# A change to a kernel

A Trainium2 kernel in raw Bass. Each change is traced through the code before it is run; then its result is given, and at the end why.

## The inputs

From the reference program:

~~~python
kernel_name = 'mk_flamingo_gated_d4_seqx_r8_67a261'
~~~

The reference program's inputs, by name, type and shape:

~~~text
x: float32 [8, 128, 128]
ctx_1024: float32 [8, 128, 128]
fside_BxSxS2_0: float32 [8, 128, 128]
mask_BxSxS2_ik1: int32 [8, 128, 128]
g_xattn: float32 [4]
g_ffn: float32 [4]
L0_xattn_igate_w: float32 [8, 384]
L0_xattn_igate_b: float32 [8]
L0_xattn_fgate_w: float32 [8, 384]
L0_xattn_fgate_b: float32 [8]
L0_xattn_ln_scale: float32 [128]
L0_ffn_Wr: float32 [8, 128]
L0_ffn_br: float32 [8]
L0_ffn_W1: float32 [8, 512, 128]
L0_ffn_b1: float32 [8, 512]
L0_ffn_W2: float32 [8, 128, 512]
L0_ffn_b2: float32 [8, 128]
L1_xattn_wq_w: float32 [128, 128]
L1_xattn_wq_b: float32 [128]
L1_xattn_wk_w: float32 [128, 128]
L1_xattn_wk_b: float32 [128]
L1_xattn_wv_w: float32 [128, 128]
L1_xattn_wv_b: float32 [128]
L1_xattn_dense_w: float32 [128, 128]
L1_xattn_dense_b: float32 [128]
L1_ffn_packed_weight: int32 [4096]
L1_ffn_weight_scale: float32 [1]
L1_ffn_bias: float32 [128]
L2_xattn_wq_k: float32 [128, 128]
L2_xattn_wq_b: float32 [128]
L2_xattn_wk_k: float32 [128, 128]
L2_xattn_wk_b: float32 [128]
L2_xattn_wv_k: float32 [128, 128]
L2_xattn_wv_b: float32 [128]
L2_xattn_wo_k: float32 [128, 128]
L2_xattn_wo_b: float32 [128]
L2_ffn_gate_w: float32 [64, 128]
L2_ffn_w_gate: float32 [64, 96, 128]
L2_ffn_w_up: float32 [64, 96, 128]
L2_ffn_w_down: float32 [64, 128, 96]
L3_xattn_wq: float32 [128, 128]
L3_xattn_wk: float32 [128, 128]
L3_xattn_wv: float32 [128, 128]
L3_xattn_wo: float32 [128, 128]
L3_xattn_rel_bias: float32 [32, 16]
L3_ffn_router_w: float32 [128, 8]
L3_ffn_gate_w: float32 [8, 128, 128]
L3_ffn_up_w: float32 [8, 128, 128]
L3_ffn_down_w: float32 [8, 128, 128]
L3_ffn_shared_gate_w: float32 [128, 256]
L3_ffn_shared_up_w: float32 [128, 256]
L3_ffn_shared_down_w: float32 [256, 128]
~~~

## The kernel

This version passes the check below. Parts that the changes do not touch are left out, as marked.

~~~python
from contextlib import ExitStack
import numpy as np
import concourse.bass as bass
from concourse import mybir
NB, S, D = 8, 128, 128
TOK = NB * S
HALF = TOK // 2
F0, E0 = 512, 8
F2, E2, K2 = 96, 64, 8
F3, E3 = 128, 8
H0, DH0 = 8, 16
NH, DH = 16, 8
CH0 = E0 * F0 // 128
# ... lines 14 to 16 left out
NBUCKET = 32
W_GATES = 0
W_R0 = 120
W_ATT = (128, 640, 1152)
# ... lines 21 to 30 left out
def gated_mix_program(nc, t, out):
    fp32, fp16, bf16 = mybir.dt.float32, mybir.dt.float16, mybir.dt.bfloat16
    i32, u32 = mybir.dt.int32, mybir.dt.uint32
    ALU, ACT, AX = mybir.AluOpType, mybir.ActivationFunctionType, mybir.AxisListType.X
    ctx = ExitStack()
    with ctx:
        def sb(name, shape, dt=fp32):
            return ctx.enter_context(nc.sbuf_tensor(name, shape, dt))
        sems = {}
        def sem(name):
            if name not in sems:
                sems[name] = ctx.enter_context(nc.semaphore(name))
            return sems[name]
# ... lines 44 to 51 left out
        XH, XL = sb("XH", [128, NB, S], fp16), sb("XL", [128, NB, S], fp16)
        CF = sb("CF", [128, NB, S])
        CHI, CLO = sb("CHI", [128, NB, S], fp16), sb("CLO", [128, NB, S], fp16)
        WF = sb("WF", [128, W_ALL])
        WH, WL = sb("WH", [128, W_ALL], fp16), sb("WL", [128, W_ALL], fp16)
        BF = sb("BF", [1, B_ALL])
        BH, BL = sb("BH", [1, B_ALL], fp16), sb("BL", [1, B_ALL], fp16)
        ONES = sb("ONES", [128, 128], fp16)
        EYE, EYEH = sb("EYE", [128, 128]), sb("EYEH", [128, 128], fp16)
        JM2 = sb("JM2", [128, 2, 128], fp16)
        FLIP = sb("FLIP", [128, 128], fp16)
# ... lines 63 to 72 left out
        B1 = sb("B1", [128, CH0])
        B2F, B2H, B2L = sb("B2F", [E0, D]), sb("B2H", [E0, D], fp16), sb("B2L", [E0, D], fp16)
        GPT = sb("GPT", [128, NB, S])
        NMA, NMB = sb("NMA", [128, NB, S], fp16), sb("NMB", [128, NB, S], fp16)
        DGH, DGL = sb("DGH", [128, 128], fp16), sb("DGL", [128, 128], fp16)
        IOTA = sb("IOTA", [128, 8])
        CW = sb("CW", [128, NB, 128], fp16)
        CT = sb("CT", [128, TOK], fp16)
        WRH, WRL = sb("WRH", [128, 8, 128], fp16), sb("WRL", [128, 8, 128], fp16)
# ... lines 82 to 84 left out
        ONE8 = sb("ONE8", [128, 4, 32])
        KONE = sb("KONE", [128, 2, 128], fp16)
        MB = sb("MB", [128, 2, 4, 128], fp16)
        MF = sb("MF", [128, 3, NH])
        QM = sb("QM", [128, 2, 4, S], fp16)
        REC = sb("REC", [128, 128])
        AT = sb("AT", [128, 2, S])
        ATH, ATL = sb("ATH", [128, 2, S], fp16), sb("ATL", [128, 2, S], fp16)
        RB = sb("RB", [NBUCKET, NH])
        OH = sb("OH", [NBUCKET, 2, 256])
        TV = sb("TV", [NH, 2, 256])
        UF, DF = sb("UF", [128, 2, 256]), sb("DF", [128, 2, 128])
# ... lines 97 to 102 stand in the diff
        SHARED = sb("SHARED", [128, 16896])
        def piece(at, n, dt=fp32, parts=128):
            view = SHARED[0:parts, at:at + (n if dt in (fp32, i32) else n // 2)]
            return view if dt == fp32 else view.bitcast(dt)
        PF, PG = (piece(at, 2048).rearrange("p (g n) -> p g n", g=4) for at in (0, 2048))
        TLO = piece(6144, 2048, fp16).rearrange("p (e n) -> p e n", e=4)
        KU, QU = (piece(at, 4 * TOK, fp16).rearrange("p (g b s) -> p g b s", g=4, b=NB) for at in (8192, 10240))
        TBF = (piece(2048, 2048), piece(4096, 2048))
        TBH, TBL = (piece(at, 4096, fp16).rearrange("p (i n) -> p i n", i=2) for at in (12288, 14336))
        IG, FG, EG, LF, CS, AG, MG, NG = (piece(TOK * i, TOK, parts=H0) for i in range(8))
        CTOK = piece(8192, 1024)
        HHID = piece(9216, 1024).rearrange("p (b d) -> p b d", b=NB)
# ... lines 115 to 117 left out
        AR = piece(11776, 2 * H0 * S, parts=40).rearrange("p (u n) -> p u n", u=2)
        NDEL = piece(13824, H0 * S, parts=H0)
        MI = piece(14848, 2 * NB * S, i32).rearrange("p (i n) -> p i n", i=2)
        CAUS = sb("CAUS", [128, 128])
        KSH, KSL = sb("KSH", [128, 2, S], fp16), sb("KSL", [128, 2, S], fp16)
        QSH, QSL = sb("QSH", [128, 2, 2, S], fp16), sb("QSL", [128, 2, 2, S], fp16)
        AM, DM, CM = (piece(at, 1024).rearrange("p (w n) -> p w n", w=2) for at in (10240, 14848, 15872))
        CMH, CML = sb("CMH", [128, 2, 2, 512], fp16), sb("CML", [128, 2, 2, 512], fp16)
        V17H, V17L = sb("V17H", [128, NB, H0, DH0 + 1], fp16), sb("V17L", [128, NB, H0, DH0 + 1], fp16)
        OA = sb("OA", [128, NB, H0, DH0 + 1])
        EN, NRM = sb("EN", [128, NB * H0]), sb("NRM", [128, NB * H0])
        LG, LE, LM, LK = (piece(at, NB * E2).rearrange("p (b e) -> p b e", b=NB) for at in (6144, 6656, 7168, 7680))
        M8 = sb("M8", [128, NB, 8])
        I8 = sb("I8", [128, NB, 8], u32)
        I8F = sb("I8F", [128, NB, 2])
        ZS = sb("ZS", [128, 4, NB])
# ... lines 134 to 139 stand in the diff
        AMX = sb("AMX", [128, 4, NB])
        XS = piece(2048, NB * D).rearrange("p (b d) -> p b d", b=NB)
        XQ, XQT = (piece(at, NB * D, fp16).rearrange("p (b d) -> p b d", b=NB) for at in (4096, 5120))
        def products(pe, dst, pairs, start=True, stop=True):
            for i, (l, r) in enumerate(pairs):
                last = pe.matmul(dst, l, r, start=start and i == 0, stop=stop and i == len(pairs) - 1)
            return last
        def settled(eng, name):
            eng.sem_inc(sem("settled_" + name), 1)
        def three(lh, ll, rh, rl):
            return [(lh, rh), (lh, rl), (ll, rh)]
        CONSTS = 8
        def sp_loads(sp):
            for name, dst, src in (
                ("x", X[:], t["x"]), ("eye", EYE[:], t["eye"]), ("wsmall", WF[:], t["wsmall"]), ("ctxt", CF[:], t["ctxt"]),
                ("gb", GB[:], t["gb"]), ("bqk", BQK[:], t["bqk"]), ("lom", LOM[:], t["lom"]), ("ctok", CTOK, t["ctok"]), ("ar", AR[:], t["ar"]), ("al", AL[:], t["al"]),
                ("ndel", NDEL[:], t["ndel"]), ("caus", CAUS[:], t["caus"]), ("jm2", JM2[:], t["jm2"]),
                ("brow", BF[:], t["brow"]), ("kone", KONE[:], t["kone"]), ("one8", ONE8[:], t["one8"]),
            ):
                sp.dma_start(dst, src).then_inc(sem("ld_" + name), 16)
        def act_loads(act):
# ... lines 161 to 167 stand in the diff
            act.wait_ge(sem("ld_gains"), 16)
            act.activation(G[:], GF[:], ACT.Tanh).then_inc(sem("gains_done"), 1)
        def pool_consts(pool):
            pool.memset(EPS[:], -0.5).then_inc(sem("consts"), 1)
            pool.memset(RST[:, 0, :], 1.0).then_inc(sem("consts"), 1)
            pool.memset(RST[:, 1, :], 0.0).then_inc(sem("consts"), 1)
            pool.wait_ge(sem("consts"), 3)
            pool.memset(RST[:, 0, 0:TOK:S], 0.0).then_inc(sem("consts"), 1)
            pool.memset(RST[:, 1, 0:TOK:S], -1e30).then_inc(sem("consts"), 1)
            pool.iota(IOTA[:], [[1, 8]], base=0, channel_multiplier=0,
                      allow_small_or_imprecise_dtypes=True).then_inc(sem("consts"), 1)
# ... lines 179 to 182 left out
        def split(dve, hi, lo, src, k):
            dve.tensor_copy(hi, src).then_inc(sem("split"), 1)
            dve.wait_ge(sem("split"), 2 * k + 1)
            dve.tensor_tensor(lo, src, hi, ALU.subtract).then_inc(sem("split"), 1)
        def dve_weights(dve):
# ... lines 188 to 190 left out
            for a in range(2):
                wq = WF[:, W_ATT[a]:W_ATT[a] + 128]
                dve.tensor_scalar(wq, wq, DH ** -0.5, None, ALU.mult).then_inc(sem("scaled"), 1)
                dve.tensor_scalar(BQK[:, a, 0, :], BQK[:, a, 0, :], DH ** -0.5, None, ALU.mult).then_inc(sem("scaled"), 1)
            dve.wait_ge(sem("scaled"), 4)
            for i in range(2):
                dve.tensor_scalar(LOB[:, :, i, :], BQK[:, :, i, :], LOM[:, i:i + 1], None, ALU.mult).then_inc(sem("lob"), 1)
# ... lines 198 to 205 left out
            split(dve, B2H[:], B2L[:], B2F[:], 3)
# ... lines 207 to 211 left out
        def dve_consts(dve):
            dve.wait_ge(sem("ld_eye"), 16)
            dve.tensor_copy(EYEH[:], EYE[:]).then_inc(sem("eyes"), 1)
            dve.tensor_scalar(DGH[:], EYE[:], MASK_HI, None, ALU.mult).then_inc(sem("eyes"), 1)
            dve.tensor_scalar(DGL[:], EYE[:], MASK_LO, None, ALU.mult).then_inc(sem("eyes"), 1)
            dve.wait_ge(sem("ld_masks"), 16)
            for i, m in enumerate((NMA, NMB)):
                dve.tensor_scalar(m[:].rearrange("p b s -> p (b s)"), MI[:, i, :], -MASK_UNIT, MASK_UNIT,
                                  ALU.mult, ALU.add).then_inc(sem("eyes"), 1)
            dve.wait_ge(sem("gains_done"), 1)
            dve.wait_ge(sem("ld_lns"), 16)
            dve.tensor_scalar(LSG[:], LNS[:], G[:, 0:1], None, ALU.mult).then_inc(sem("eyes"), 1)
            dve.wait_ge(sem("ld_fb1"), 16)
            dve.tensor_scalar(FB1G[:], FB1[:], G[:, 5:6], None, ALU.mult).then_inc(sem("eyes"), 1)
        def ln_stats(dve, k, b, s, src=X):
            dve.bn_stats(STAT[:, s, :], src[:, b, :]).then_inc(sem("ln_stat"), 1)
        def ln_mean(dve, k, b, s):
            dve.wait_ge(sem("ln_stat"), NB * k + b + 1)
            if not (isinstance(b, int) and s == b):
                dve.wait_ge(sem("ln_xn"), NB * k + b)
            dve.bn_aggr(MV[:, s, :], STAT[:, s, :]).then_inc(sem("ln_mv"), 1)
        def ln_rstd(pool, k, b, s):
            pool.wait_ge(sem("ln_mv"), NB * k + b + 1)
            pool.tensor_scalar(VE[:, s:s + 1], MV[:, s, 1:2], 1e-5, None, ALU.add).then_inc(sem("ln_var"), 1)
            pool.wait_ge(sem("ln_var"), NB * k + b + 1)
            pool.tensor_tensor(RSTD[:, s:s + 1], VE[:, s:s + 1], EPS[:], ALU.pow).then_inc(sem("ln_rstd"), 1)
        def ln_apply(dve, k, b, s, to, src=X):
            dve.wait_ge(sem("ln_rstd"), NB * k + b + 1)
            dve.tensor_scalar(XN[:, to, :], src[:, b, :], MV[:, s, 0:1], RSTD[:, s:s + 1],
                              ALU.subtract, ALU.mult).then_inc(sem("ln_xn"), 1)
        def norm_dve(dve, k, src=X):
            for b in range(NB):
                ln_stats(dve, k, b, b, src)
            for b in range(NB):
                ln_mean(dve, k, b, b)
            for b in range(NB):
                ln_apply(dve, k, b, b, b, src)
# ... lines 249 to 258 left out
        def turn_act(act, j):
            for i in range(2):
                act.wait_ge(sem("xt_turned"), NB * j + 4 * (i + 1))
                act.activation(XH[:, 4 * i:4 * i + 4, :].rearrange("p b s -> p (b s)"), bank(i), ACT.Copy)\
                    .then_inc(sem("xt_high"), 4)
        def turn_dve(dve, j):
            for i in range(2):
                dve.wait_ge(sem("xt_high"), NB * j + 4 * (i + 1))
                dve.tensor_tensor(XL[:, 4 * i:4 * i + 4, :].rearrange("p b s -> p (b s)"), bank(i),
                                  XH[:, 4 * i:4 * i + 4, :].rearrange("p b s -> p (b s)"),
                                  ALU.subtract).then_inc(sem("xt_low"), 4)
# ... lines 270 to 273 left out
        def turn_one_act(act, j, b):
            act.wait_ge(sem("xt_turned"), NB * j + b + 1)
            act.activation(XH[:, b, :], bank(5)[:, 0:128], ACT.Copy).then_inc(sem("xt_high"), 1)
        def turn_one_dve(dve, j, b):
            dve.wait_ge(sem("xt_high"), NB * j + b + 1)
            dve.tensor_tensor(XL[:, b, :], bank(5)[:, 0:128], XH[:, b, :], ALU.subtract).then_inc(sem("xt_low"), 1)
# ... lines 280 to 283 left out
        def gates_pe(pe):
            pe.wait_ge(sem("split"), 4)
            for i in range(2):
                pairs = []
                for c, (rh, rl) in ((1, (CHh, CLh)), (2, (CHh, CLh)), (0, (XHh, XLh))):
                    w = slice(W_GATES + 40 * c, W_GATES + 40 * c + 40)
                    pairs += three(WH[:, w], WL[:, w], rh[i], rl[i])
                products(pe, bank(6 + i)[0:40, :], pairs[:6], stop=False)
                pe.wait_ge(sem("xt_low"), 4 * i + 4)
                products(pe, bank(6 + i)[0:40, :], pairs[6:], start=False).then_inc(sem("gates"), 1)
        def gates_act(act):
            act.wait_ge(sem("gates"), 2)
            act.wait_ge(sem("ld_gb"), 16)
            act.activation(IG, bank(6, 2)[0:H0, :], ACT.Identity, bias=GB[0:H0, :]).then_inc(sem("g_biased"), 1)
            act.activation(FG, bank(6, 2)[32:32 + H0, :], ACT.Identity, bias=GB[32:32 + H0, :])\
# ... lines 299 to 302 left out
            act.activation(EG, EG, ACT.Ln, bias=1.0).then_inc(sem("g_exp"), 1)
            act.wait_ge(sem("n_turned"), NB)
            act.activation(EN[:], bank(5)[:, 0:NB * H0], ACT.Exp, scale=-1.0).then_inc(sem("n_exp"), 1)
        def gates_dve(dve):
            dve.wait_ge(sem("g_biased"), 2)
            dve.wait_ge(sem("consts"), CONSTS)
            dve.scalar_tensor_tensor(EG, FG, -1.0, FG, ALU.mult, ALU.min).then_inc(sem("g_negabs"), 1)
            dve.wait_ge(sem("g_exp"), 2)
            dve.scalar_tensor_tensor(LF, FG, 0.0, EG, ALU.min, ALU.subtract).then_inc(sem("g_rows"), 1)
            dve.wait_ge(sem("g_rows"), 1)
            dve.tensor_tensor_scan(CS, RST[:, 0, :], LF, 0.0, ALU.mult, ALU.add).then_inc(sem("g_rows"), 1)
            dve.wait_ge(sem("g_rows"), 2)
            dve.tensor_tensor(AG, IG, CS, ALU.subtract).then_inc(sem("g_rows"), 1)
            dve.wait_ge(sem("g_rows"), 3)
            dve.tensor_tensor_scan(MG, RST[:, 1, :], AG, -1e30, ALU.add, ALU.max).then_inc(sem("g_rows"), 1)
            dve.wait_ge(sem("g_rows"), 4)
            dve.tensor_tensor(NG, CS, MG, ALU.add).then_inc(sem("g_rows"), 1)
# ... lines 320 to 326 left out
        def mlstm_pool(pool, b, u, first=False):
# ... lines 328 to 331 left out
            pool.tensor_tensor(QSH[:, u], over(XH[:, b, :], 2), JM2[:], ALU.mult).then_inc(sem("m_prep"), 1)
            pool.tensor_tensor(QSL[:, u], over(XL[:, b, :], 2), JM2[:], ALU.mult).then_inc(sem("m_prep"), 1)
            pool.tensor_tensor(AR[0:H0, u, :].rearrange("p (h s) -> p h s", h=H0), over(row(MG, b), H0),
                               NDEL[:].rearrange("p (h s) -> p h s", h=H0), ALU.mult).then_inc(sem("m_prep"), 1)
        def mlstm_pe(pe, b, u, first=False):
            pe.wait_ge(sem("m_prep"), 5 * b + 5)
            pe.wait_ge(sem("m_al"), b + 1)
            for w in range(2):
                if not first:
                    pe.wait_ge(sem("m_c"), 2 * b + w - 1)
                for g in (2 * w, 2 * w + 1):
                    r = slice(32 * g, 32 * g + 32)
                    last = products(pe, bank(6 * w + g % 2)[:, 0:256],
                                    three(KSH[r, u, :], KSL[r, u, :],
# ... lines 346 to 352 left out
        def mlstm_pv(pe, b, u, first=False):
            for w in range(2):
# ... lines 355 to 357 left out
                for h in range(4 * w, 4 * w + 4):
                    p = slice(128 * (h % 4), 128 * (h % 4) + 128)
                    last = products(pe, bank(4)[:, 17 * h:17 * h + 17],
# ... lines 361 to 363 left out
        def mlstm_al(act, b, u, first=False):
            if not first:
                act.wait_ge(sem("m_arg"), 2 * b - 2)
            act.activation(AL[32:32 + H0, u, :], row(AG, b), ACT.Copy).then_inc(sem("m_al"), 1)
        def mlstm_act(act, b, u, first=False):
# ... lines 369 to 371 left out
            for w in range(2):
# ... lines 373 to 375 left out
                act.activation(CMH[:, u, w, :], CM[:, w, :], ACT.Copy).then_inc(sem("m_hi"), 1)
        def mlstm_out(act, b):
            act.wait_ge(sem("m_pv"), b + 1)
            act.activation(OA[:, b].rearrange("p h d -> p (h d)"), bank(4)[:, 0:136], ACT.Copy)\
                .then_inc(sem("m_out"), 1)
        def mlstm_dve(dve, b, u, first=False):
# ... lines 382 to 386 left out
            for w in range(2):
# ... lines 388 to 391 left out
                dve.tensor_tensor(CM[:, w, :].rearrange("p (g n) -> p g n", g=2),
                                  bank(6 * w, 2).rearrange("p (g n) -> p g n", g=2)[:, :, 0:256],
                                  DM[:, w, :].rearrange("p (g n) -> p g n", g=2), ALU.mult).then_inc(sem("m_c"), 1)
            for w in range(2):
                dve.wait_ge(sem("m_hi"), 2 * b + w + 1)
                dve.tensor_tensor(CML[:, u, w, :], CM[:, w, :], CMH[:, u, w, :], ALU.subtract)\
                    .then_inc(sem("m_lo"), 1)
        def mlstm_finish_dve(dve):
# ... lines 400 to 402 left out
            dve.scalar_tensor_tensor(NRM[:], sums[:, :, DH0], -1.0, sums[:, :, DH0], ALU.mult, ALU.max)\
# ... lines 404 to 407 left out
            dve.tensor_scalar(NRM[:], NRM[:], 1e-6, None, ALU.add).then_inc(sem("m_fin"), 1)
# ... lines 409 to 411 left out
            dve.tensor_tensor(HHID.rearrange("p b (h d) -> p (b h) d", h=H0), sums[:, :, 0:DH0], along(EN[:], DH0),
                              ALU.mult).then_inc(sem("m_fin"), 1)
# ... lines 414 to 416 left out
            dve.tensor_tensor(HHID, XN[:], over(LSG[:], NB), ALU.mult).then_inc(sem("m_fin"), 1)
            dve.wait_ge(sem("m_fin"), 6)
            dve.tensor_tensor(X[:], X[:], HHID, ALU.add).then_inc(sem("m_fin"), 1)
            dve.wait_ge(sem("m_fin"), 7)
        ROUTES = ((E0, W_R0), (E2, W_R2), (E3, W_R3))
        R_EXP = (None, 1 + 2 * NB + 2, 1 + 2 * NB + 1)
        def route_pe(pe, m):
# ... lines 424 to 428 left out
            for b in range(NB):
# ... lines 430 to 432 left out
                last = products(pe, logits[:, b, :], pairs)
            last.then_inc(sem("r_logits"), 1)
            pe.wait_ge(sem("r_weights"), m + 1)
            turned = bank(3).bitcast(fp16)
# ... lines 437 to 439 left out
        def route_act(act, m):
# ... lines 441 to 445 left out
            act.activation(CT[:], bank(3).bitcast(fp16), ACT.Copy).then_inc(sem("r_ct"), 1)
        def route_dve(dve, m):
# ... lines 448 to 450 left out
            def step(ins, wait=True):
                steps[0] += 1
                ins.then_inc(sem(f"r{m}_step"), 1)
                if wait:
                    dve.wait_ge(sem(f"r{m}_step"), steps[0])
            dve.wait_ge(sem("r_logits"), m + 1)
            lg, lm, le, lk = LG[:, :, 0:E], LM[:, :, 0:E], LE[:, :, 0:E], LK[:, :, 0:E]
            step(dve.tensor_copy(lg, logits))
            for b in range(NB):
                step(dve.max(M8[:, b, :], LG[:, b, 0:E]), b == NB - 1)
            if m == 1:
                for b in range(NB):
                    step(dve.match_replace(LM[:, b, 0:E], M8[:, b, :], LG[:, b, 0:E], -3e38), b == NB - 1)
                step(dve.tensor_tensor(lk, lm, lg, ALU.not_equal))
                step(dve.tensor_tensor(lm, lg, along(M8[:, :, 0], E), ALU.subtract))
                assert steps[0] == R_EXP[m]
                dve.wait_ge(sem("r_exp"), m)
                step(dve.tensor_reduce(ZS[:, 0, :], le, AX, ALU.add))
                step(dve.tensor_tensor(le, le, lk, ALU.mult))
                step(dve.tensor_reduce(ZS[:, 1, :], le, AX, ALU.add))
                step(dve.scalar_tensor_tensor(ZS[:, 2, :], ZS[:, 0, :], 1e-20, ZS[:, 1, :], ALU.mult, ALU.add))
                step(dve.reciprocal(ZS[:, 3, :], ZS[:, 2, :]))
                step(dve.tensor_tensor(le, le, along(ZS[:, 3, :], E), ALU.mult))
                step(dve.tensor_copy(CW[:, :, 0:E], le))
                dve.tensor_tensor(CW[:, :, E:2 * E], le, CW[:, :, 0:E], ALU.subtract).then_inc(sem("r_weights"), 1)
                return
            for b in range(NB):
                step(dve.max_index(I8[:, b, :], M8[:, b, :], LG[:, b, 0:E]), b == NB - 1)
            if m == 2:
                step(dve.tensor_tensor(lm, lg, along(M8[:, :, 0], E), ALU.subtract))
                assert steps[0] == R_EXP[m]
            step(dve.tensor_copy(I8F[:], I8[:, :, 0:2]))
# ... lines 483 to 486 left out
            step(dve.tensor_tensor(lk, over(IOTA[:], NB), along(I8F[:, :, 0], E), ALU.is_equal))
            step(dve.tensor_tensor(lg, over(IOTA[:], NB), along(I8F[:, :, 1], E), ALU.is_equal))
            step(dve.tensor_tensor(lk, lk, lg, ALU.add))
            dve.wait_ge(sem("r_exp"), m)
            step(dve.tensor_reduce(ZS[:, 0, :], le, AX, ALU.add))
            step(dve.reciprocal(ZS[:, 1, :], ZS[:, 0, :]))
            step(dve.tensor_tensor(le, le, along(ZS[:, 1, :], E), ALU.mult))
            step(dve.tensor_tensor(le, le, lk, ALU.mult))
            step(dve.memset(CW[:, :, E:E + 1], 1.0))
            step(dve.tensor_copy(CW[:, :, 0:E], le))
            dve.tensor_tensor(CW[:, :, 16:16 + E], le, CW[:, :, 0:E], ALU.subtract).then_inc(sem("r_weights"), 1)
        MOE = (dict(n=CH0, at=0, gat=0, gated=False), dict(n=CH2, at=CH0, gat=0, gated=True),
               dict(n=CH3, at=CH0 + CH2, gat=CH2, gated=True))
        def moe_sp(sp, m, c, u, first=False):
            M = MOE[m]
            a = M["at"] + c
            n = 256 if M["gated"] else 128
            if not first:
                sp.wait_ge(sem("e_up_ready"), 2 * a - 2)
            settled(sp, "sp")
            sp.dma_start(UF[:, u, 0:n], t[f"up{m}"][c]).then_inc(sem(f"e_up_in{u}"), 16)
            if not first:
# ... lines 509 to 523 stand in the diff
            pool.wait_ge(sem("e_up_ready"), 2 * a + 1)
            pool.tensor_tensor(UL[:, u, 0:n], UF[:, u, 0:n], UH[:, u, 0:n], ALU.subtract)\
                .then_inc(sem("e_up_ready"), 1)
        def moe_pool_down(pool, m, c, u, h, first=False):
            M = MOE[m]
            a = M["at"] + c
            if not first:
                pool.wait_ge(sem("e_down"), 2 * a - 2)
            pool.wait_ge(sem(f"e_down_in{u}"), 16 * (M["at"] // 2 + 1) + 16 * h)
            settled(pool, "pool")
            pool.tensor_copy(DNH[:, u, :], DF[:, u, :]).then_inc(sem("e_down_ready"), 1)
            pool.wait_ge(sem("e_down_ready"), 2 * a + 1)
            pool.tensor_tensor(DNL[:, u, :], DF[:, u, :], DNH[:, u, :], ALU.subtract)\
                .then_inc(sem("e_down_ready"), 1)
        def moe_pe_up(pe, m, c, u, h, hf, first=False):
            M = MOE[m]
# ... lines 540 to 546 stand in the diff
            if M["gated"]:
                if not (isinstance(ga, int) and ga == 0):
# ... lines 549 to 601 stand in the diff
            step(1, 1, 0)
# ... lines 603 to 608 stand in the diff
            def step(c, u, h):
                fresh = m == 0 and isinstance(c, int)
                moe_pool_up(pool, m, c, u, h, first=fresh)
                moe_pool_down(pool, m, c, u, h, first=fresh)
            chunks(pool, m, step)
        def moe_pe(pe, m):
            n = MOE[m]["n"]
            pe.wait_ge(sem("r_ct"), m + 1)
# ... lines 617 to 633 stand in the diff
                if b % 4 == 3:
                    last.then_inc(sem("y_turned"), 1)
# ... lines 636 to 662 stand in the diff
                xs = X[:, 4 * i:4 * i + 4, :].rearrange("p b d -> p (b d)")
                dve.scalar_tensor_tensor(xs, bank(i), G[:, g:g + 1], xs, ALU.mult, ALU.add).then_inc(sem("x_moe"), 1)
            dve.wait_ge(sem("x_moe"), 2 * (m + 1))
        ATT = (dict(nm=1, masks=3, at=0), dict(nm=3, masks=4, at=3 * NB), dict(nm=1, masks=3, at=7 * NB))
        PROJ = 18
        def proj_steps(a, which):
            jobs = [("v", i, 0) for i in range(2)] + [(c, i, g) for c in "kq" for i in range(2) for g in range(4)]
            for e, (c, i, g) in enumerate(jobs):
                if c in which:
                    yield PROJ * a + e, bank((2, 3, 6, 7)[e % 4]), c, i, g
        def fourfold(dve, a):
            for dst, src in ((WRH, WH), (WRL, WL)):
                src = src[:, W_ATT[a]:W_ATT[a] + 256].rearrange("p (x d) -> p x d", d=DH)
                dve.tensor_copy(dst[:].rearrange("p w (j c d) -> p (w j) c d", j=4, c=4),
                                src.unsqueeze(2).to_broadcast([128, 32, 4, DH])).then_inc(sem("fourfold"), 1)
        def proj_pe(pe, a, which):
            pe.wait_ge(sem("fourfold"), 2 * a + 2)
            for e, dst, c, i, g in proj_steps(a, which):
# ... lines 681 to 684 left out
                if c == "v":
                    v, o = slice(W_ATT[a] + 256, W_ATT[a] + 384), B_ATT[min(a, 1)] + 256
                    for b in range(4 * i, 4 * i + 4):
                        pairs = three(CHI[:, b, :], CLO[:, b, :], WH[:, v], WL[:, v])
                        if a < 2:
                            pairs += [(ONES[0:1, :], w[:, o:o + 128]) for w in (BH, BL)]
                        last = products(pe, dst[:, 128 * (b % 4):128 * (b % 4) + 128], pairs)
                else:
                    w = 4 * "qk".index(c) + g
                    rh, rl = (XHh[i], XLh[i]) if c == "q" else (CHh[i], CLh[i])
                    last = products(pe, dst, three(WRH[:, w], WRL[:, w], rh, rl))
                last.then_inc(sem("p_done"), 1)
        def proj_act(act, a, which):
            for e, bk, c, i, g in proj_steps(a, which):
                act.wait_ge(sem("p_done"), e + 1)
                if c == "v":
                    if a == 0 and i == 0:
                        act.wait_ge(sem("consts32"), 2)
                    dst = bass.AP(V32[:].tensor, V32[:, 4 * i, 0, 0:1].offset,
                                  [V32[:].ap[0], [4 * 32, 16], [32 + DH, 4], [1, DH]])
                    act.activation(dst, bk.rearrange("p (x j d) -> p x j d", j=4, d=DH), ACT.Copy).then_inc(sem("p_lo"), 1)
                else:
# ... lines 707 to 709 left out
                    act.activation(TLO[:, e % 4, :], bk, ACT.Identity, bias=LOB[:, a, k, g:g + 1],
                                   scale=LOM[:, k:k + 1]).then_inc(sem("p_hi"), 1)
        def proj_dve(dve, a, which):
            for e, bk, c, i, g in proj_steps(a, which):
# ... lines 714 to 717 left out
                dve.scalar_tensor_tensor(dst, bk, BQK[:, a, "qk".index(c), g:g + 1], TLO[:, e % 4, :], ALU.add, ALU.subtract)\
                    .then_inc(sem("p_lo"), 1)
        def att_rows(pe, a, b, u, j):
# ... lines 721 to 729 left out
            if a == 1:
                last = products(pe, bank(j % 2), [(d[:], over(NMA[:, b, :], 4)) for d in (DGH, DGL)], start=False)
            if a == 2:
                last = products(pe, bank(j % 2), [(FLIP[:], biased(TBH[:, 0], j))], start=False)
# ... lines 734 to 736 left out
        def att_max(dve, a, b, u, j):
            n = NB * a + b
            dve.wait_ge(sem("a_rows"), 4 * n + j + 1)
            src = bank(j % 2).rearrange("p (g s) -> p g s", g=4)
            dst = MF[:, 0, 4 * j:4 * j + 4] if a == 1 else MB[:, u, :, 32 * j + 24]
            dve.tensor_reduce(dst, src, AX, ALU.max, negate=True).then_inc(sem("a_max"), 1)
        def att_max_split(dve, a, b, u):
# ... lines 744 to 749 left out
            dve.tensor_scalar(mb[:, :, :, 24], mf[0], 1.0 / MAX_UNITS[0], None, ALU.mult).then_inc(sem("a_msplit"), 1)
            dve.wait_ge(sem("a_msplit"), s(1))
            dve.scalar_tensor_tensor(mf[1], mb[:, :, :, 24], -MAX_UNITS[0], mf[0], ALU.mult, ALU.add).then_inc(sem("a_msplit"), 1)
            dve.wait_ge(sem("a_msplit"), s(2))
            dve.tensor_scalar(mb[:, :, :, 25], mf[1], 1.0 / MAX_UNITS[1], None, ALU.mult).then_inc(sem("a_msplit"), 1)
            dve.wait_ge(sem("a_msplit"), s(3))
            dve.scalar_tensor_tensor(mf[2], mb[:, :, :, 25], -MAX_UNITS[1], mf[1], ALU.mult, ALU.add).then_inc(sem("a_msplit"), 1)
            dve.wait_ge(sem("a_msplit"), s(4))
            dve.tensor_copy(mb[:, :, :, 26], mf[2]).then_inc(sem("a_msplit"), 1)
        def att_max_pe(pe, a, b, u):
# ... lines 760 to 768 left out
            for g in range(4):
                last = pe.transpose(bank(6).bitcast(fp16)[:, 128 * g:128 * g + 128], MB[:, u, g, :], EYEH[:])
            last.then_inc(sem("a_mt"), 1)
        def att_max_act(act, a, b, u):
# ... lines 773 to 776 left out
            act.activation(QM[:, u].rearrange("p g s -> p (g s)"), bank(6).bitcast(fp16)[:, 0:512], ACT.Copy)\
                .then_inc(sem("a_qm"), 1)
        def att_cols(pe, a, b, u, j):
# ... lines 780 to 791 left out
            if a == 2:
                pairs += [(FLIP[:], biased(tb[:, 1], j)) for tb in (TBH, TBL)]
            products(pe, dst, pairs, start=False).then_inc(sem("a_cols"), 1)
# ... lines 795 to 800 left out
        def att_group(pool, b, j):
            pool.wait_ge(sem("a_exp"), 4 * (NB + b) + j + 1)
            pool.tensor_tensor(PG[:, j, :].rearrange("p (g s) -> p g s", g=4),
                               PF[:, j, :].rearrange("p (g s) -> p g s", g=4), over(GPT[:, b, :], 4), ALU.mult)\
                .then_inc(sem("a_group"), 1)
        def att_pv(pe, a, b, u, j):
# ... lines 807 to 817 left out
            src = PG if a == 1 else PF
            for g in range(4):
                last = pe.matmul(bank(4)[32 * g:32 * g + 32, 0:128], V32[:, b, 4 * g + j, :], src[:, j, 128 * g:128 * g + 128],
                                 start=False, stop=j == 3, skip_group_check=True)
            last.then_inc(sem("a_pv"), 1)
        def att_norm(dve, a, b, u):
# ... lines 824 to 827 left out
            dve.tensor_tensor(AT[:, u, :], bank(4)[:, 0:128], REC[:], ALU.mult).then_inc(sem("a_norm"), 1)
        def att_high(act, a, b, u):
            n = NB * a + b
            act.wait_ge(sem("a_norm"), n + 1)
            act.activation(ATH[:, u, :], AT[:, u, :], ACT.Copy).then_inc(sem("a_at_hi"), 1)
        def att_low(dve, a, b, u):
            n = NB * a + b
            dve.wait_ge(sem("a_at_hi"), n + 1)
            dve.tensor_tensor(ATL[:, u, :], AT[:, u, :], ATH[:, u, :], ALU.subtract).then_inc(sem("a_at_lo"), 1)
        def att_out(pe, a, b, u):
# ... lines 838 to 840 left out
            pairs = three(ATH[:, u, :], ATL[:, u, :], WH[:, o], WL[:, o])
# ... lines 842 to 844 left out
            products(pe, bank(7)[:, 0:128], pairs).then_inc(sem("a_out"), 1)
        def att_x(dve, a, b, u):
            n = NB * a + b
            dve.wait_ge(sem("a_out"), n + 1)
            dve.scalar_tensor_tensor(X[:, b, :], bank(7)[:, 0:128], G[:, a + 1:a + 2], X[:, b, :], ALU.mult, ALU.add)\
# ... lines 850 to 965 left out
        def t5_act(act):
            act.wait_ge(sem("t5_values"), 1)
            act.activation(TV[:].rearrange("h i n -> h (i n)"), bank(3)[0:NH, :], ACT.Copy).then_inc(sem("t5_values"), 1)
        def t5_sp(sp):
            sp.wait_ge(sem("t5_values"), 2)
            sp.dma_start(t["t5"], TV[:]).then_inc(sem("t5_out"), 16)
            sp.wait_ge(sem("t5_out"), 16)
            sp.wait_ge(sem("x_moe"), 2)
# ... lines 974 to 977 left out
        def t5_dve(dve):
# ... lines 979 to 982 left out
            dve.tensor_tensor(TBL[:, 1, :], TBF[1], TBH[:, 1, :], ALU.subtract).then_inc(sem("t5_split"), 1)
        def quant_dve(dve):
# ... lines 985 to 999 left out
            dve.tensor_scalar(AMX[:, 3, :], AMX[:, 2, :], 127.0, None, ALU.mult).then_inc(sem("q_step"), 1)
            dve.wait_ge(sem("q_step"), 9)
            dve.tensor_tensor(XS[:], XN[:], along(AMX[:, 3, :], D), ALU.mult).then_inc(sem("q_step"), 1)
            dve.reciprocal(AMX[:, 0, :], AMX[:, 3, :]).then_inc(sem("q_step"), 1)
            dve.wait_ge(sem("q_step"), 11)
            dve.tensor_scalar(XS[:], XS[:], ROUND, ROUND, ALU.add, ALU.subtract).then_inc(sem("q_step"), 1)
# ... lines 1006 to 1011 left out
            for i in range(2):
                dve.wait_ge(sem("q_product"), i + 1)
                dve.tensor_tensor(XS[:, 4 * i:4 * i + 4, :], bank(4 + i).rearrange("p (b d) -> p b d", b=4),
                                  along(AMX[:, 1, 4 * i:4 * i + 4], D), ALU.mult).then_inc(sem("q_step"), 1)
            dve.wait_ge(sem("q_step"), 15)
            dve.tensor_tensor(X[:], X[:], XS[:], ALU.add).then_inc(sem("x_quant"), 1)
            dve.wait_ge(sem("x_quant"), 1)
            dve.tensor_tensor(X[:], X[:], over(FB1G[:], NB), ALU.add).then_inc(sem("x_quant"), 1)
# ... lines 1020 to 1039 left out
        def _(sp):
            sp_loads(sp)
            moe_loads(sp, 0)
            t5_sp(sp)
            moe_loads(sp, 1)
            moe_loads(sp, 2)
            sp.wait_ge(sem("x_moe"), 6)
            sp.dma_start(out, X[:]).then_inc(sem("stored"), 16)
            sp.wait_ge(sem("stored"), 16)
        @block.gpsimd
        def _(pool):
# ... lines 1051 to 1058 left out
            with pool.Fori(1, NB // 2) as i:
# ... lines 1060 to 1076 left out
        def _(act):
# ... lines 1078 to 1087 left out
            with act.Fori(1, NB // 2 - 1) as i:
# ... lines 1089 to 1122 left out
        def _(dve):
# ... lines 1124 to 1131 left out
            with dve.Fori(0, NB // 2 - 1) as i:
# ... lines 1133 to 1161 left out
        def _(pe):
# ... lines 1163 to 1168 left out
            with pe.Fori(1, NB // 2) as i:
# ... lines 1170 to 1205 left out
def _layout(i):
    f32, f16 = np.float32, np.float16
# ... lines 1208 to 1214 left out
    r["masks"] = np.stack([m.transpose(1, 0, 2).reshape(S, -1), m.transpose(2, 0, 1).reshape(S, -1)], axis=1)
# ... lines 1216 to 1218 left out
    blank = np.zeros((D, 24), f32)
# ... lines 1220 to 1227 left out
    r["wsmall"] = np.concatenate(packed, axis=1)
    r["brow"] = np.concatenate([a[f"L1_xattn_{w}_b"] for w in ("wq", "wk", "wv", "dense")]
                               + [a[f"L2_xattn_{w}_b"] for w in ("wq", "wk", "wv", "wo")] + [a["L0_ffn_br"]])[None, :]
    bqk = np.zeros((4, 4, DH, 3, 2, 4), f32)
# ... lines 1232 to 1235 left out
    r["gb"] = np.concatenate([a["L0_xattn_igate_b"], np.zeros(24, f32), a["L0_xattn_fgate_b"]])[:, None]
    r["b1"] = a["L0_ffn_b1"].reshape(CH0, 128).T
    r["b2"] = a["L0_ffn_b2"]
    r["rel"] = a["L3_xattn_rel_bias"]
    r["packed"] = a["L1_ffn_packed_weight"].reshape(32, 128).T
    r["wscale"] = np.broadcast_to(a["L1_ffn_weight_scale"], (128, 1))
    r["up0"] = a["L0_ffn_W1"].reshape(CH0, 128, D).transpose(0, 2, 1)
    r["down0"] = a["L0_ffn_W2"].transpose(0, 2, 1).reshape(CH0, 128, D)
    r["up1"] = np.concatenate([a[f"L2_ffn_{w}"].reshape(CH2, 128, D).transpose(0, 2, 1) for w in ("w_gate", "w_up")], axis=2)
    r["down1"] = a["L2_ffn_w_down"].transpose(0, 2, 1).reshape(CH2, 128, D)
    shared = [a[f"L3_ffn_shared_{w}_w"].reshape(D, 2, 128).transpose(1, 0, 2) for w in ("gate", "up")]
    r["up2"] = np.concatenate([np.concatenate([a["L3_ffn_gate_w"], shared[0]]),
                               np.concatenate([a["L3_ffn_up_w"], shared[1]])], axis=2)
    r["down2"] = np.concatenate([a["L3_ffn_down_w"], a["L3_ffn_shared_down_w"].reshape(2, 128, D)])
    p = np.arange(128)
    r["eye"] = np.eye(128, dtype=f32)
    r["flip"] = np.eye(128, dtype=f16)[::-1]
    r["lom"] = (p[:, None] % 32 // DH == np.array([2, 1])).astype(f32)
    r["one8"] = np.broadcast_to(np.arange(32) // DH == np.arange(4)[:, None], (128, 4, 32)).astype(f32)
    kone = np.zeros((4, 32, 2, 128), f16)
# ... lines 1256 to 1259 left out
    r["jm2"] = np.repeat(((p[:, None] % 32) // DH0 == np.arange(2)).astype(f16)[:, :, None], S, axis=2) * f16(DH0 ** -0.5)
    r["caus"] = np.where(p[:, None] <= p, 0.0, -1e30).astype(f32)
    same = np.repeat(np.eye(H0, dtype=f32)[:, :, None], S, axis=2).reshape(H0, H0 * S)
    r["ndel"] = -same
    ar = np.zeros((40, 2, H0 * S), f32)
    ar[32:] = same[:, None]
    r["ar"] = ar
    al = np.zeros((40, 2, 128), f32)
    al[:H0] = 1
    r["al"] = al
    i255 = np.arange(255) - 127
    oh = np.zeros((NBUCKET, 2, 256), f32)
    oh[_buckets(i255), 0, np.arange(255)] = 1
# ... lines 1273 to 1282 stand in the diff
        sel[c, expert, q] = 1
        sel[c, E2 + expert, q] = 1
    r["sel1"] = sel
    sel = np.zeros((CH3, 128, 128), f16)
    for c in range(CH3):
        sel[c, min(c, E3)] = 1
        if c < E3:
            sel[c, 16 + c] = 1
    r["sel2"] = sel
    return {k: np.ascontiguousarray(v) for k, v in r.items()}
def kernel(**inputs):
# ... lines 1294 to 1297 left out
    for name, array in _layout(inputs).items():
        arrays["in_" + name] = array
        t[name] = nc.dram_tensor("in_" + name, array.shape, mybir.dt.from_np(array.dtype), kind="ExternalInput").ap()
# ... lines 1301 to 1305 left out
~~~

## The check

Each version is built for the chip and then run in the instruction-level simulator with its race detector on. The run must end, and the outputs must be finite and agree with the reference within bounds. A version can fail by a data race, a semaphore race, a deadlock, NaN or inf, wrong values, a read of memory that it has not written, or a refusal by the build. The simulator fills memory that was never written with NaN and refuses most reads of bytes that still belong to an earlier tile. The race detector takes semaphore waits and drains, with what follows from them, as order. Queue order serves between TensorE's matmuls and transposes, except in the row-tile case below; on another engine it does not order a compute instruction's write after an earlier compute instruction's read, whatever the distance. It also counts as data races, when nothing orders them, two engines on one PSUM bank and 32-partition quadrant, reads included; two matmuls from different row tiles of one tiling mode into one bank and quadrant; and two Pool instructions in which different Q7 cores both read or both write the same 16 partitions, the cores being counted from each operand's start partition. A wait on an engine's compute instruction covers its earlier compute instructions. Most reads of SBUF or PSUM bytes last written under another tensor's name are refused, padding included.

## Change 1, to the kernel above

~~~diff
--- before.py
+++ after.py
@@ -97,6 +97,7 @@
         UH, UL = sb("UH", [128, 2, 256], fp16), sb("UL", [128, 2, 256], fp16)
         DNH, DNL = sb("DNH", [128, 2, 128], fp16), sb("DNL", [128, 2, 128], fp16)
         SEL = sb("SEL", [128, 2, 128], fp16)
+        SELE = sb("SELE", [128, E0, 128], fp16)
         PS = ctx.enter_context(nc.psum_tensor("PS", [128, 8 * 512], fp32))
         def bank(i, n=1):
             return PS[:, 512 * i:512 * (i + n)]
@@ -134,6 +135,8 @@
         SG, TG, HF = (piece(at, 1024).rearrange("p (i n) -> p i n", i=2) for at in (1024, 2048, 3072))
         HHI, HLO = (piece(at, 2048, fp16).rearrange("p (u i n) -> p u i n", u=2, i=2) for at in (4096, 5120))
         YS = piece(0, TOK)
+        RH = [piece(at, 1024).rearrange("p (i n) -> p i n", i=2) for at in (1024, 2048)]
+        OWN = piece(3072, 1024).rearrange("p (i n) -> p i n", i=2)
         PKI, PKE = sb("PKI", [128, 32], i32), sb("PKE", [128, 4, 32], i32)
         WT = sb("WT", [128, 128], fp16)
         WSC = sb("WSC", [128, 1])
@@ -161,7 +164,7 @@
             for name, dst, src in (
                 ("gains", GF, t["gains"]), ("lns", LNS, t["lns"]), ("fb1", FB1, t["fb1"]),
                 ("b1", B1, t["b1"]), ("b2", B2F, t["b2"]), ("gpt", GPT, t["gpt"]), ("masks", MI, t["masks"]),
-                ("flip", FLIP, t["flip"]), ("rb", RB, t["rel"]), ("oh", OH, t["onehot"]),
+                ("flip", FLIP, t["flip"]), ("sele", SELE, t["sele"]), ("rb", RB, t["rel"]), ("oh", OH, t["onehot"]),
                 ("pk", PKI, t["packed"]), ("wsc", WSC, t["wscale"]),
             ):
                 act.dma_start(dst[:], src).then_inc(sem("ld_" + name), 16)
@@ -509,15 +512,20 @@
                 sp.wait_ge(sem("e_down_ready"), 2 * a - 2)
             settled(sp, "sp")
             sp.dma_start(DF[:, u, :], t[f"down{m}"][c]).then_inc(sem(f"e_down_in{u}"), 16)
-            if not first:
-                sp.wait_ge(sem("e_weight"), 2 * a - 2)
+            if m == 0:
+                return
+            if not (isinstance(c, int) and M["gat"] + c < 2):
+                sp.wait_ge(sem("e_weight"), 2 * (M["gat"] + c) - 2)
             settled(sp, "sp")
             sp.dma_start(SEL[:, u, :], t[f"sel{m}"][c]).then_inc(sem(f"e_sel_in{u}"), 16)
         def moe_pool_up(pool, m, c, u, h, first=False):
             M = MOE[m]
             a, n = M["at"] + c, 256 if M["gated"] else 128
             if not first:
-                pool.wait_ge(sem("e_weight"), 2 * a - 2)
+                if m == 0 or (isinstance(c, int) and M["gat"] + c < 2):
+                    pool.wait_ge(sem("e_gate"), 2 * a - 2)
+                else:
+                    pool.wait_ge(sem("e_weight"), 2 * (M["gat"] + c) - 2)
             pool.wait_ge(sem(f"e_up_in{u}"), 16 * (M["at"] // 2 + 1) + 16 * h)
             settled(pool, "pool")
             pool.tensor_copy(UH[:, u, 0:n], UF[:, u, 0:n]).then_inc(sem("e_up_ready"), 1)
@@ -540,7 +548,8 @@
             a, ga = M["at"] + c, M["gat"] + c
             if hf == 0:
                 pe.wait_ge(sem("e_up_ready"), 2 * a + 2)
-                pe.wait_ge(sem(f"e_sel_in{u}"), 16 * (M["at"] // 2 + 1) + 16 * h)
+                if M["gated"]:
+                    pe.wait_ge(sem(f"e_sel_in{u}"), 16 * (M["gat"] // 2 + 1) + 16 * h)
             if not first:
                 pe.wait_ge(sem("e_act"), 2 * a + hf - 1)
             products(pe, bank(hf), three(UH[:, u, 0:128], UL[:, u, 0:128], XHh[hf], XLh[hf])).then_inc(sem("e_gate"), 1)
@@ -549,53 +558,75 @@
                     pe.wait_ge(sem("e_gated"), 2 * ga + hf - 1)
                 products(pe, bank(2 + hf), three(UH[:, u, 128:256], UL[:, u, 128:256], XHh[hf], XLh[hf]))\
                     .then_inc(sem("e_up"), 1)
+            if not M["gated"]:
+                return
+            if not (isinstance(ga, int) and ga == 0):
+                pe.wait_ge(sem("e_hidden"), 2 * ga + hf - 1)
+            products(pe, bank(4 + hf), [(SEL[:, u, :], CT[:, HALF * hf:HALF * hf + HALF])]).then_inc(sem("e_weight"), 1)
+        def moe_pe_own(pe, ex, hf, first=False):
+            if not (isinstance(ex, int) and ex == 0):
+                pe.wait_ge(sem("e_own"), 2 * ex + hf - 1)
             if not first:
-                pe.wait_ge(sem("e_hidden"), 2 * a + hf - 1)
-            products(pe, bank(4 + hf), [(SEL[:, u, :], CT[:, HALF * hf:HALF * hf + HALF])]).then_inc(sem("e_weight"), 1)
-        def moe_pe_down(pe, m, c, u, hf, start=False, stop=False):
+                settled(pe, "pe")
+            pe.matmul(bank(4 + hf), SELE[:, ex, :] if first else SELE[:, bass.ds(ex, 1), :].rearrange("p o n -> p (o n)"),
+                      CT[:, HALF * hf:HALF * hf + HALF], start=True, stop=True).then_inc(sem("e_owner"), 1)
+        def moe_pe_down(pe, m, c, u, hf, start=False, stop=False, at=6, kept=None):
             a = MOE[m]["at"] + c
             pe.wait_ge(sem("e_down_ready"), 2 * a + 2)
             pe.wait_ge(sem("e_low"), 2 * a + hf + 1)
-            products(pe, bank(6 + hf), three(DNH[:, u, :], DNL[:, u, :], HHI[:, u, hf, :], HLO[:, u, hf, :]),
+            if kept is not None:
+                pe.wait_ge(sem("e_kept"), kept + hf)
+            products(pe, bank(at + hf), three(DNH[:, u, :], DNL[:, u, :], HHI[:, u, hf, :], HLO[:, u, hf, :]),
                      start=start, stop=stop).then_inc(sem("e_down"), 1)
         def moe_act_silu(act, m, c, u, hf, first=False):
             M = MOE[m]
             a = M["at"] + c
             act.wait_ge(sem("e_gate"), 2 * a + hf + 1)
-            if not first:
-                if M["gated"]:
-                    if not (isinstance(c, int) and M["gat"] + c == 0):
-                        act.wait_ge(sem("e_gated"), 2 * (M["gat"] + c) + hf - 1)
-                else:
-                    act.wait_ge(sem("e_hidden"), 2 * a + hf - 1)
             if M["gated"]:
+                if not (isinstance(c, int) and M["gat"] + c == 0):
+                    act.wait_ge(sem("e_gated"), 2 * (M["gat"] + c) + hf - 1)
                 act.activation(SG[:, hf, :], bank(hf), ACT.Silu).then_inc(sem("e_act"), 1)
             else:
+                if not first:
+                    act.wait_ge(sem("e_low"), 2 * a + hf - 3)
                 settled(act, "act")
-                act.activation(SG[:, hf, :], bank(hf), ACT.Relu, bias=B1[:, bass.ds(c, 1)]).then_inc(sem("e_act"), 1)
+                act.activation(RH[u][:, hf, :], bank(hf), ACT.Relu, bias=B1[:, bass.ds(c, 1)]).then_inc(sem("e_act"), 1)
         def moe_act_high(act, m, c, u, hf, early=False):
-            a = MOE[m]["at"] + c
-            act.wait_ge(sem("e_hidden"), 2 * a + hf + 1)
+            M = MOE[m]
+            a = M["at"] + c
+            if M["gated"]:
+                act.wait_ge(sem("e_hidden"), 2 * (M["gat"] + c) + hf + 1)
+            else:
+                act.wait_ge(sem("e_act"), 2 * a + hf + 1)
             if not early:
                 act.wait_ge(sem("e_down"), 2 * a - 4 + hf + 1)
-            act.activation(HHI[:, u, hf, :], HF[:, hf, :], ACT.Copy).then_inc(sem("e_high"), 1)
-        def moe_dve_hidden(dve, m, c, u, hf, first=False):
+            act.activation(HHI[:, u, hf, :], (HF if M["gated"] else RH[u])[:, hf, :], ACT.Copy).then_inc(sem("e_high"), 1)
+        def moe_dve_hidden(dve, m, c, u, hf):
             M = MOE[m]
             a, ga = M["at"] + c, M["gat"] + c
             dve.wait_ge(sem("e_act"), 2 * a + hf + 1)
-            if not first:
-                dve.wait_ge(sem("e_low"), 2 * a + hf - 1)
-            if M["gated"]:
-                dve.wait_ge(sem("e_up"), 2 * ga + hf + 1)
-                dve.tensor_tensor(TG[:, hf, :], SG[:, hf, :], bank(2 + hf), ALU.mult).then_inc(sem("e_gated"), 1)
-                dve.wait_ge(sem("e_gated"), 2 * ga + hf + 1)
-            dve.wait_ge(sem("e_weight"), 2 * a + hf + 1)
-            src = TG if M["gated"] else SG
-            dve.tensor_tensor(HF[:, hf, :], src[:, hf, :], bank(4 + hf), ALU.mult).then_inc(sem("e_hidden"), 1)
+            dve.wait_ge(sem("e_low"), 2 * a + hf - 1)
+            dve.wait_ge(sem("e_up"), 2 * ga + hf + 1)
+            dve.tensor_tensor(TG[:, hf, :], SG[:, hf, :], bank(2 + hf), ALU.mult).then_inc(sem("e_gated"), 1)
+            dve.wait_ge(sem("e_gated"), 2 * ga + hf + 1)
+            dve.wait_ge(sem("e_weight"), 2 * ga + hf + 1)
+            dve.tensor_tensor(HF[:, hf, :], TG[:, hf, :], bank(4 + hf), ALU.mult).then_inc(sem("e_hidden"), 1)
         def moe_dve_low(dve, m, c, u, hf):
             a = MOE[m]["at"] + c
             dve.wait_ge(sem("e_high"), 2 * a + hf + 1)
-            dve.tensor_tensor(HLO[:, u, hf, :], HF[:, hf, :], HHI[:, u, hf, :], ALU.subtract).then_inc(sem("e_low"), 1)
+            src = HF if MOE[m]["gated"] else RH[u]
+            dve.tensor_tensor(HLO[:, u, hf, :], src[:, hf, :], HHI[:, u, hf, :], ALU.subtract).then_inc(sem("e_low"), 1)
+        def moe_dve_own(dve, ex, hf, first=False):
+            dve.wait_ge(sem("e_owner"), 2 * ex + hf + 1)
+            if not (isinstance(ex, int) and ex == 0):
+                dve.wait_ge(sem("e_kept"), 2 * ex + hf - 1)
+            dve.tensor_copy(OWN[:, hf, :], bank(4 + hf)).then_inc(sem("e_own"), 1)
+        def moe_dve_keep(dve, ex, hf, at):
+            dve.wait_ge(sem("e_own"), 2 * ex + hf + 1)
+            dve.wait_ge(sem("e_down"), 8 * ex + 7 + hf)
+            settled(dve, "dve")
+            dve.copy_predicated(YS[:, HALF * hf:HALF * hf + HALF], OWN[:, hf, :].bitcast(i32), bank(at + hf))\
+                .then_inc(sem("e_kept"), 1)
         def chunks(eng, m, step):
             n = MOE[m]["n"]
             step(0, 0, 0)
@@ -603,6 +634,58 @@
             with eng.Fori(0, n // 2 - 1) as i:
                 step(2 * i + 2, 0, i + 1)
                 step(2 * i + 3, 1, i + 1)
+        def experts(eng, step):
+            for k in range(8):
+                step(k, k % 2, k // 2, k // 4, k)
+            with eng.Fori(1, E0 // 2) as i:
+                for k in range(8):
+                    step(8 * i + k, k % 2, 4 * i + k // 2, 2 * i + k // 4, k)
+        OUT = (6, 2)
+        def moe0_pe(pe):
+            pe.wait_ge(sem("ld_sele"), 16)
+            def step(c, u, h, ex, k):
+                first = isinstance(c, int)
+                if k % 4 == 0:
+                    for hf in range(2):
+                        moe_pe_own(pe, ex, hf, first=first)
+                for hf in range(2):
+                    moe_pe_up(pe, 0, c, u, h, hf, first=first and c == 0)
+                if not (first and c == 0):
+                    for hf in range(2):
+                        moe_pe_down(pe, 0, c - 1, 1 - u, hf, start=k % 4 == 1, stop=k % 4 == 0, at=OUT[(k + 7) // 4 % 2],
+                                    kept=None if first or k % 4 != 1 else 2 * ex - 3)
+            experts(pe, step)
+            for hf in range(2):
+                moe_pe_down(pe, 0, CH0 - 1, 1, hf, stop=True, at=OUT[1])
+            pe.wait_ge(sem("e_own"), 2 * E0)
+            for hf in range(2):
+                products(pe, bank(4 + hf), [(b2, CT[0:E0, HALF * hf:HALF * hf + HALF]) for b2 in (B2H[:], B2L[:])])\
+                    .then_inc(sem("e_bias"), 1)
+        def moe0_act(act):
+            act.wait_ge(sem("ld_b1"), 16)
+            def step(c, u, h, ex, k):
+                static = isinstance(c, int)
+                for hf in range(2):
+                    moe_act_silu(act, 0, c, u, hf, first=static and c < 2)
+                    moe_act_high(act, 0, c, u, hf, early=static and c < 2)
+            experts(act, step)
+        def moe0_dve(dve):
+            def step(c, u, h, ex, k):
+                for hf in range(2):
+                    moe_dve_low(dve, 0, c, u, hf)
+                if k % 4 in (1, 2) and not (isinstance(c, int) and k < 4):
+                    moe_dve_keep(dve, ex - 1, k % 4 - 1, OUT[1 - k // 4])
+                if k % 4 == 3:
+                    for hf in range(2):
+                        moe_dve_own(dve, ex, hf, first=isinstance(c, int))
+            experts(dve, step)
+            for hf in range(2):
+                moe_dve_keep(dve, E0 - 1, hf, OUT[1])
+            dve.wait_ge(sem("e_kept"), 2 * E0)
+            for hf in range(2):
+                ys = YS[:, HALF * hf:HALF * hf + HALF]
+                dve.wait_ge(sem("e_bias"), hf + 1)
+                dve.tensor_tensor(ys, ys, bank(4 + hf), ALU.add).then_inc(sem("y_biased"), 1)
         def moe_loads(sp, m):
             chunks(sp, m, lambda c, u, h: moe_sp(sp, m, c, u, first=m == 0 and isinstance(c, int)))
         def moe_pool(pool, m):
@@ -617,17 +700,18 @@
             pe.wait_ge(sem("xt_low"), NB * MOE_TURN[m])
             def step(c, u, h):
                 for hf in range(2):
-                    moe_pe_up(pe, m, c, u, h, hf, first=m == 0 and isinstance(c, int) and c == 0)
+                    moe_pe_up(pe, m, c, u, h, hf)
                 if not (isinstance(c, int) and c == 0):
                     for hf in range(2):
                         moe_pe_down(pe, m, c - 1, 1 - u, hf, start=isinstance(c, int) and c == 1)
-            chunks(pe, m, step)
-            for hf in range(2):
-                moe_pe_down(pe, m, n - 1, 1, hf, stop=m > 0)
-                if m == 0:
-                    products(pe, bank(6 + hf), [(b2, CT[0:E0, HALF * hf:HALF * hf + HALF]) for b2 in (B2H[:], B2L[:])],
-                             start=False).then_inc(sem("e_bias"), 1)
-            pe.wait_ge(sem("y_out"), m + 1)
+            if m == 0:
+                moe0_pe(pe)
+                pe.wait_ge(sem("y_biased"), 2)
+            else:
+                chunks(pe, m, step)
+                for hf in range(2):
+                    moe_pe_down(pe, m, n - 1, 1, hf, stop=True)
+                pe.wait_ge(sem("y_out"), m)
             for b in range(NB):
                 last = pe.transpose(bank(b // 4)[:, 128 * (b % 4):128 * (b % 4) + 128],
                                     YS[:, 128 * b:128 * b + 128], EYE[:])
@@ -636,27 +720,27 @@
         def moe_act(act, m):
             n = MOE[m]["n"]
             if m == 0:
-                act.wait_ge(sem("ld_b1"), 16)
+                moe0_act(act)
+                return
             def step(c, u, h):
-                static = isinstance(c, int)
                 for hf in range(2):
-                    moe_act_silu(act, m, c, u, hf, first=m == 0 and static and c == 0)
+                    moe_act_silu(act, m, c, u, hf)
                 for hf in range(2):
-                    moe_act_high(act, m, c, u, hf, early=m == 0 and static)
+                    moe_act_high(act, m, c, u, hf)
             chunks(act, m, step)
             act.wait_ge(sem("e_down"), 2 * (MOE[m]["at"] + n))
-            if m == 0:
-                act.wait_ge(sem("e_bias"), 2)
             act.activation(YS[:], bank(6, 2), ACT.Copy).then_inc(sem("y_out"), 1)
         def moe_dve(dve, m):
             n = MOE[m]["n"]
             def step(c, u, h):
-                static = isinstance(c, int)
                 for hf in range(2):
-                    moe_dve_hidden(dve, m, c, u, hf, first=m == 0 and static and c == 0)
+                    moe_dve_hidden(dve, m, c, u, hf)
                 for hf in range(2):
                     moe_dve_low(dve, m, c, u, hf)
-            chunks(dve, m, step)
+            if m == 0:
+                moe0_dve(dve)
+            else:
+                chunks(dve, m, step)
             g = 4 + (0, 2, 3)[m]
             for i in range(2):
                 dve.wait_ge(sem("y_turned"), 2 * m + i + 1)
@@ -1273,10 +1357,7 @@
     oh[_buckets(-i255), 1, np.arange(255)] = 1
     r["onehot"] = oh
     q = np.arange(128)
-    sel = np.zeros((CH0, 128, 128), f16)
-    for c in range(CH0):
-        sel[c, c // (CH0 // E0)] = 1
-    r["sel0"] = sel
+    r["sele"] = np.repeat(np.eye(128, E0, dtype=f16)[:, :, None], 128, axis=2)
     sel = np.zeros((CH2, 128, 128), f16)
     for c in range(CH2):
         expert = (128 * c + q) // F2
~~~

### Trace

1. The hunks in order.
 - SELE `[128, E0, 128]` fp16 is added.
 - RH[0], RH[1] and OWN become views of SHARED at 1024, 2048 and 3072.
 - `sele` joins the ACT loads.
 - `moe_sp` skips SEL for m=0, and its wait is re-indexed by `gat`.
 - `moe_pool_up` waits on e_gate or e_weight.
 - `moe_pe_up` drops the weight matmul when not gated.
 - `moe_pe_own` uses banks 4/5 and e_owner. `moe_pe_down` gains `at` and `kept`.
 - ACT Relu goes to RH[u], and the HHI/HLO sources change.
 - `moe_dve_own` and `moe_dve_keep` add e_own, e_kept and `copy_predicated` into YS.
 - `experts`, `moe0_pe`, `moe0_act` and `moe0_dve` add output banks (6,2) and y_biased.
 - y_out is renumbered, and host `sel0` becomes `sele`.

2. SELE. Its growth is 8*128*2 = 2048 B per partition. The total cannot be formed because declarations are left out. Host `np.eye(128, E0)` repeated over axis 2 gives `SELE[k, ex, m] = 1` where k = ex, so `out[m, n] = CT[ex, n]`. PE waits `ld_sele` 16 before the first use. The name `sel0` is gone, and `if m == 0: return` comes before `t[f"sel{m}"]`.

3. Loop indices. `experts` gives c = 0..7, then i = 1..3 gives c = 8i+k up to 31, h = c//2 and ex = c//4. SP and Pool use `chunks` with h = i+1 for c = 2i+2, so the same u and h. CH0 = 32.

4. UH reuse. For m=0, c=2, Pool waits e_gate 2, which is both halves of chunk 0. At c=31 it waits 60, and chunk 29 hf 1 is increment 60. For m=1, c=0, a=32, it waits e_gate 62, chunk 30 done. At ga=2 it waits e_weight 2, which follows that chunk's gate and up matmuls on PE. For m=2, ga=48, it waits 94, chunk ga=46 complete. All hold.

5. SEL. SP loads ga=0,1 freely, since nothing used SEL earlier. At ga=2 it waits e_weight 2, the reader of slot 0. PE waits `16 * (gat // 2 + 1) + 16 * h`: 16 at ga=0 and 16*25 at m=2, c=0, after 24 loads per slot. Consistent.

6. ACT side of m=0. Relu at (c,hf) writes RH[u] after `e_low` 2c+hf-3. At c=2, hf=0 that is 1, low(0,0), the last reader of RH[0]. High waits e_act 2c+hf+1, its own Relu, so the ACT read-after-write is covered. HHI reuse waits e_down 2c-3+hf, which is down(c-2,hf). HLO reuse by DVE follows e_high, which carries that e_down wait. Bank hf reuse by PE waits e_act 2c+hf-1, Relu of c-1. No gap remains.

7. Is a down group started in the wrong bank? In step c PE does chunk c-1 at `OUT[(k + 7) // 4 % 2]`. k=1..4 gives index 0 (bank 6), k=5..7 gives index 1 (bank 2), and k=0 in the loop gives 7//4 = 1 (bank 2), chunk 8i-1 of an odd expert. Start falls at k=1 and k=5, stop at k=4 and k=0. The tail chunk 31 goes to OUT[1]. The Trainium skill's page on PSUM says `first_mm` clears its whole bank over the quadrants written. Each half has its own bank and each group is finished before the next starts there, so no partial sum is cut.

8. Does DVE read the output in time and without a bank conflict? keep(ex,hf) waits e_down 8ex+7+hf. Chunk 4ex+3, hf is increment 2(4ex+3)+hf+1, the same number. k=1,2 use OUT[1] for the preceding odd expert, and k=5,6 use OUT[0] for the even one. PE restarts a bank for ex after `kept + hf` = 2ex-3+hf, exactly keep(ex-2,hf). For ex=2 the values are 1 and 2. Static ex=0,1 need none. PE meanwhile writes the other pair.

9. OWN and banks 4/5. PE own(ex,hf) waits e_own 2ex+hf-1, the copy of ex-1. At ex=1 static the test `ex == 0` is false, so it waits 1 and 2. DVE own(ex,hf) overwrites OWN after e_kept 2ex+hf-1, keep(ex-1,hf). keep waits e_own 2ex+hf+1. Bias matmuls wait e_own 16, and DVE adds after e_kept 16 and e_bias. PE transposes wait y_biased 2.

10. Can this deadlock? low(c) needs high(c), which needs down(c-2), issued in PE step c-1. keep(ex-1) in DVE step 4ex+1 needs down(4ex-1), issued in PE step 4ex. own(ex) in DVE step 4ex+3 needs PE step 4ex. PE step 4ex+4 needs own(ex) and holds nothing low(4ex+3) needs, since down(4ex+1) was issued in step 4ex+2. PE's kept wait at step 4ex+1 is met by DVE steps 4ex-3 and 4ex-2. The tail has the same shape. No cycle.

11. Operands of `copy_predicated`: one PSUM input (the limit on the Trainium skill's PSUM page), an SBUF mask bitcast to i32, and an SBUF destination, all starting at partition 0. 1.0 has non-zero bits and 0.0 has none. Successive keeps of one YS half are ordered by own's e_kept wait, so even a destination counted as read is ordered.

12. Who writes YS first? YS is SHARED 0..1023. Before this phase the printed code puts IG there on 8 partitions only. The other partitions may be unwritten, and the new code has no memset. The predicated copy leaves unowned columns alone, and a column is read only by the final add and transposes. Each token must be owned by exactly one expert. The m=0 weights stand in left-out lines 483-486. `R_EXP[0]` is None (no exp), and old `sel0` took only row c//4 with no low part, which fits an exact 0/1 weight. With that every column is written before the add. If the simulator treated the kept destination as a read, it could be refused; the printed lines do not show that.

13. m=1 and m=2. a=32 gives e_act 63, e_low 63 and e_down 61, against m=0 totals of 64 each. e_hidden, e_weight and e_gated now count ga from 0, and PE, ACT, DVE, SP and Pool all use ga. y_out goes to 1 at m=1 and 2 at m=2, and PE waits m. SG, TG and HF over RH and OWN are written after PE work that follows x_moe; OWN's reads were closed by e_kept 16.

14. Banks 2/3 are newly written during m=0. The route's bank 3 is read before `r_ct`, which PE awaits. The placement of t5's bank 3 copy and of early projections is in left-out lines; nothing printed shows an overlap.

15. Weighing. The counts agree at the first, middle and last trips. The riskiest new access is the predicated write over unwritten YS, closed by the one-hot ownership and the final e_kept 16 wait. The forecast is a pass, with residual doubt on the kept destination and on t5's use of bank 3.

Verdict before the run: it passes the check (chance of passing: 76 in 100).

### Result

The version passed the check. It also gave the right result on a Trainium2 chip.

## Why change 1 passed

A near version failed with a data race:

~~~text
PsumBankConflict: PSUM bank conflict (core 0): PE WRITE(PS) and the earlier DVE READ(PS) both use PSUM bank 4, partitions 0-31, and nothing orders them: the earlier instruction is DVE instruction #274 and engine PE is only synchronized with DVE instructions through #273.
Prior Instruction I-2849 : DVE TensorCopy wait:S[e_kept]>=R[DVE_tmp_2846] out=[dt.float32@SHARED_set+3072:[[16896, 128], [1, 512]]] in=[dt.float32@PS_set+2048:[[4096, 128], [1, 512]]]  update:S[e_own]++1
[cut]
~~~

From that version to this one:

~~~diff
--- before.py
+++ after.py
@@ -658,4 +658,5 @@
             for hf in range(2):
                 moe_pe_down(pe, 0, CH0 - 1, 1, hf, stop=True, at=OUT[1])
+            pe.wait_ge(sem("e_own"), 2 * E0)
             for hf in range(2):
                 products(pe, bank(4 + hf), [(b2, CT[0:E0, HALF * hf:HALF * hf + HALF]) for b2 in (B2H[:], B2L[:])])\
~~~

The tightest spot is the end of `moe0_pe`, where the bias products reuse banks 4 and 5, from which DVE copies the owner rows into OWN. `moe_pe_own` waits `e_own` at `2 * ex + hf - 1`, so for ex = 7 PE has waited only for 13 and 14, the copies of expert 6. The copies of expert 7 are increments 15 and 16. The tail downs wait `e_low` 63 and 64, but DVE issues `moe_dve_low` of chunk 31 before `moe_dve_own(dve, 7, hf)`, so those waits do not cover the copies. `pe.wait_ge(sem("e_own"), 2 * E0)` waits for 16 and covers both.

The near version lacks that one line. Its message names the pair: a PE write of bank 4 against DVE #274, a TensorCopy from `PS_set+2048` (bank 4) to `SHARED_set+3072` (OWN, hf = 0), with PE synchronized only through #273, likely the `moe_dve_low` that gave `e_low` 64. The deciding rule is in the message and in the Trainium skill's page on PSUM: two engines on one bank and quadrant must be ordered. Here the products would also overwrite bytes still being copied. The near version on a chip: not run.

The trace in hindsight. The forecast was right. Step 9 decided it: it set `moe_pe_own`'s wait of 2ex+hf-1 beside "Bias matmuls wait e_own 16". It did not spell out that PE otherwise stops at 14 of 16. The pass settles two doubts of steps 12 and 14: in the simulator the predicated copy over YS was not refused, and the use of banks 2 and 3 in this phase met no conflict. Step 12's one-hot ownership rested on the left-out routing lines, and step 14's placement of t5 on left-out schedule lines. Step 15 ranked the YS write as riskiest, whereas the near version broke at the bank 4 handover.

To carry over. When a loop hands a PSUM bank between PE and another engine with a wait that lags one trip, and a tail then reuses the bank, count whether the tail waits for the last trip's reader. A wait on an earlier instruction of that reader's queue does not cover it.
